# Tail of the GNN edge pipeline: first late message piece moved ahead of the edge counts, and the last two self-feature projection steps moved behind the final message sums

A Trainium2 kernel in raw Bass, reviewed for correctness before it was run.

## The reference

~~~python
import numpy as np
import jax
import jax.numpy as jnp
def _softmax(x, axis=-1):
    return jax.nn.softmax(x, axis=axis)
def _gelu(x):
    return jax.nn.gelu(x, approximate=True)
def _silu(x):
    return jax.nn.silu(x)
def _sigmoid(x):
    return jax.nn.sigmoid(x)
def _layernorm(x, axis=-1, eps=1e-05):
    m = jnp.mean(x, axis=axis, keepdims=True)
    v = jnp.var(x, axis=axis, keepdims=True)
    return (x - m) / jnp.sqrt(v + eps)
def _scatter_add(tgt, idx, src, axis=0):
    return tgt.at[idx].add(src)
def _segment_sum(src, seg, n):
    return jax.ops.segment_sum(src, seg, n)
kernel_name = 'mk_gnn_preln_d1_gnn_r32_7c4d70'
def setup_inputs(seed: int=0):
    np.random.seed(seed)
    _w = jnp.asarray
    def _rec_inputs():
        import jax
        import jax.numpy as jnp
        _gk = jax.random.key(seed)
        x = -0.000202 + 1 * jax.random.normal(jax.random.fold_in(_gk, 1), (3125, 128), jnp.float32)
        _s = jax.random.randint(jax.random.fold_in(_gk, 2), (50000,), 0, 3125, jnp.int32)
        _d = jax.random.randint(jax.random.fold_in(_gk, 3), (50000,), 0, 3125, jnp.int32)
        _loop = jnp.arange(3125, dtype=jnp.int32)
        src = jnp.concatenate([_s, _d, _loop])
        dst = jnp.concatenate([_d, _s, _loop])
        _o = jnp.argsort(dst, stable=True)
        src = src[_o]
        dst = dst[_o]
        edge_attr_3 = -3.57403e-05 + 0.999761 * jax.random.normal(jax.random.fold_in(_gk, 12), (103125, 3), jnp.float32)
        return (x, src, dst, edge_attr_3)
    x, src, dst, edge_attr_3 = _rec_inputs()
    def _L0_gnn_setup():
        import jax, jax.numpy as jnp
        import numpy as np
        N_NODES = 50000
        N_EDGES = 50000
        IN_FEAT = 128
        INTER_DIM = 128
        OUT_FEAT = 128
        EDGE_DIM = 3
        LEAKY_SLOPE = 0.01
        key = jax.random.key(seed)
        k = jax.random.split(key, 7)
        h = jax.random.normal(k[0], (N_NODES, IN_FEAT), dtype=jnp.float32)
        edge_w = jax.random.normal(k[1], (N_EDGES, EDGE_DIM), dtype=jnp.float32)
        W1 = jax.random.normal(k[2], (INTER_DIM, IN_FEAT + EDGE_DIM), dtype=jnp.float32) * 0.1
        W2 = jax.random.normal(k[3], (OUT_FEAT, IN_FEAT + INTER_DIM), dtype=jnp.float32) * 0.1
        b2 = jax.random.normal(k[4], (OUT_FEAT,), dtype=jnp.float32) * 0.01
        src = jax.random.randint(k[5], (N_EDGES,), 0, N_NODES, dtype=jnp.int64) if jax.config.jax_enable_x64 else jax.random.randint(k[5], (N_EDGES,), 0, N_NODES, dtype=jnp.int32)
        dst = jax.random.randint(k[6], (N_EDGES,), 0, N_NODES, dtype=src.dtype)
        return {'h': h, 'edge_w': edge_w, 'W1': W1, 'W2': W2, 'b2': b2, 'src': src, 'dst': dst}
    _L0_gnn_all = _L0_gnn_setup()
    _L0_gnn_in = {k: v for k, v in _L0_gnn_all.items() if k in ('W1', 'W2', 'b2')}
    del _L0_gnn_all
    return {'x': x, 'src': src, 'dst': dst, 'edge_attr_3': edge_attr_3, 'L0_gnn_W1': _L0_gnn_in['W1'], 'L0_gnn_W2': _L0_gnn_in['W2'], 'L0_gnn_b2': _L0_gnn_in['b2']}
def reference(x, src, dst, edge_attr_3, L0_gnn_W1, L0_gnn_W2, L0_gnn_b2):
    import jax
    import jax.numpy as jnp
    def _L0_gnn_ref(h, edge_w, W1, W2, b2, src, dst):
        import jax, jax.numpy as jnp
        import numpy as np
        N_NODES = 50000
        N_EDGES = 50000
        IN_FEAT = 128
        INTER_DIM = 128
        OUT_FEAT = 128
        EDGE_DIM = 3
        LEAKY_SLOPE = 0.01
        n_nodes = h.shape[0]
        m = jnp.concatenate([h[src], edge_w], axis=1)
        t = jax.nn.leaky_relu(m @ W1.T, negative_slope=LEAKY_SLOPE)
        s = jax.ops.segment_sum(t, dst, num_segments=n_nodes)
        deg = jax.ops.segment_sum(jnp.ones((dst.shape[0],), dtype=h.dtype), dst, num_segments=n_nodes)
        h_N = s / jnp.maximum(deg, 1.0)[:, None]
        h_total = jnp.concatenate([h, h_N], axis=1)
        return jax.nn.relu(h_total @ W2.T + b2)
    h = jnp.maximum(_layernorm(x, axis=-1), 0.0)
    x = x + _L0_gnn_ref(h, edge_attr_3, L0_gnn_W1, L0_gnn_W2, L0_gnn_b2, src, dst)
    return x
_drawn_inputs = setup_inputs
def setup_inputs(seed=0):
    import zlib
    import numpy as np
    out = dict(_drawn_inputs(seed))
    spreads = {}
    factors = {'edge_attr_3': 4.252, 'L0_gnn_b2': 8.0}
    for name, (base, spread) in spreads.items():
        noise = np.random.default_rng([zlib.crc32(name.encode()), seed]).standard_normal(out[name].shape)
        drawn = base * np.exp(spread * noise) if base else spread * noise
        out[name] = jnp.asarray(drawn.astype(out[name].dtype))
    for name, factor in factors.items():
        out[name] = (out[name] * factor).astype(out[name].dtype)
    return out
~~~

## The kernel before

This version passed the check below.

Parts that the change does not touch are left out, as marked.

~~~python
import numpy as np
P = 128
NODES, EDGES, EDIM = 3125, 103125, 3
F = 128
SLOPE, EPS = 0.01, 1e-5
TPG = 7
GROUP = TPG * P
GROUPS = -(-EDGES // GROUP)
DMA_TILES = TPG - 1
LAST_TILES = -(-(EDGES - (GROUPS - 1) * GROUP) // P)
assert LAST_TILES < TPG
LAST_STAGED = GROUPS + 1
KE = TPG * EDIM
PAIRS = ((0, 0), (0, 1), (0, 2), (1, 0), (1, 1), (2, 0))
KS = len(PAIRS) * KE
assert KS <= P
LOOPED = 2 * ((GROUPS - 5) // 2)
LATE, LAST = GROUPS - 2, GROUPS - 1
LATE_CUT = 4
LATE_PIECES = ((0, LATE_CUT), (LATE_CUT, TPG))
assert LATE_CUT * F == 512
TILES = -(-NODES // P)
FULL = NODES // P
REST = NODES - FULL * P
TPC = 5
CHUNKS = TILES // TPC
NPAD = TILES * P
WIN = 64
SHIFT = 6
assert NPAD >= NODES + 1 + WIN - 1
BANK = 512
SLOT_CREDIT = 2
def build(nc, x, src_cols, src_last, dst_cols, dst_rows, edge_rows, split_signs, w1a, w1b_rows, w2a, w2b, b2, proj, src_narrow, out):
# ... lines 34 to 37 left out
    ALU, ACT, AX = mybir.AluOpType, mybir.ActivationFunctionType, mybir.AxisListType
    ds = bass.ds
    with ExitStack() as ctx:
        def sb(name, shape, dt=fp32):
            return ctx.enter_context(nc.sbuf_tensor(name, shape, dt))
        def sem(name):
            return ctx.enter_context(nc.semaphore(name))
# ... lines 45 to 81 left out
        ones_b = sb("ones_b", [P, P], bf16)
        sums = sb("sums", [F, 2, NPAD])
        last_i = sb("last_i", [GROUPS, P], i32)
        last_n = sb("last_n", [GROUPS, P], i16)
        src_all = sb("src_all", [P, 2, P], i16)
        node_of = sb("node_of", [P, TILES, P], i16)
        hot_t = sb("hot_t", [P, 2, TILES, P], bf16)
        p_parts = sb("p_parts", [P, TILES, 3, F], bf16)
        degree = sb("degree", [P, TILES])
        inv_degree = sb("inv_degree", [P, TILES])
        p_rest = norm
        res = norm
        def upper(a):
            return a.bitcast(bf16).rearrange("p (f h) -> p f h", h=2)[:, :, 1]
        ps = ctx.enter_context(nc.psum_tensor("ps", [P, 8, BANK], fp32))
        flat = ps[:, :, :].rearrange("p b c -> p (b c)")
        edge_ps = flat[:, 0:DMA_TILES * F]
        last_ps = [ps[:, 2, 0:F], ps[:, 3, 0:F]]
        sum_ps = [flat[:, 4 * BANK:4 * BANK + 2 * WIN], flat[:, 5 * BANK:5 * BANK + 2 * WIN]]
        sum_x = flat[:, 4 * BANK + 2 * P:4 * BANK + 2 * P + 2 * WIN]
        late_x = [flat[:, b * BANK + 3 * P:b * BANK + 3 * P + WIN] for b in (4, 5)]
        low_ps = flat[:, 6 * BANK:6 * BANK + TPG * F]
        count_ps = [ps[:, n, 0:WIN] for n in range(2)]
        count_x = [ps[:, n, WIN:2 * WIN] for n in range(2)]
        degree_cols = ps[:, 1, 4 * WIN:4 * WIN + TILES]
        wide = [flat[:, 2 * b * BANK:2 * b * BANK + TPC * P] for b in range(4)]
        x_in = [sem(f"x_in{c}") for c in range(CHUNKS)]
        rest_zero = sem("rest_zero")
        early, consts = sem("early"), sem("consts")
        w1_in, w2_in, b2_in = sem("w1_in"), sem("w2_in"), sem("b2_in")
        signs_in, w1b_in = sem("signs_in"), sem("w1b_in")
        w_resting, w_ready = sem("w_resting"), sem("w_ready")
        e_resting, split_ready = sem("e_resting"), sem("split_ready")
        src_in, dst_in, dstg_in = sem("src_in"), sem("dst_in"), sem("dstg_in")
        stats_done, mv_done, std_done, rstd_done = sem("stats_done"), sem("mv_done"), sem("std_done"), sem("rstd_done")
        norm_done, turned, h_done = sem("norm_done"), sem("turned"), sem("h_done")
        proj_ps, proj_sb, proj_out = sem("proj_ps"), sem("proj_sb"), sem("proj_out")
        u_ps, u_done, u_biased = sem("u_ps"), sem("u_done"), sem("u_biased")
        span_done, dif_done, trips_done, meta_in, dstf_done = (
            sem("span_done"), sem("dif_done"), sem("trips_done"), sem("meta_in"), sem("dstf_done"))
        narrow_in, narrowed, narrow_out = sem("narrow_in"), sem("narrowed"), sem("narrow_out")
        parts0, parts1, parts2 = sem("parts0"), sem("parts1"), sem("parts2")
        staged = sem("staged")
        pool_tick = sem("pool_tick")
        late_gathered = sem("late_gathered")
        gathered = [sem("gathered0"), sem("gathered1")]
        edge_in = [sem("edge_in0"), sem("edge_in1")]
        src_all_in = [sem("src_all_in0"), sem("src_all_in1")]
        edge_done, filled, picked, last_filled, hott_ready = (
            sem("edge_done"), sem("filled"), sem("picked"), sem("last_filled"), sem("hott_ready"))
        low_done, t_ready, rest_ready, parts_ready, hot_ready = (
            sem("low_done"), sem("t_ready"), sem("rest_ready"), sem("parts_ready"), sem("hot_ready"))
        sums_ready, summed = sem("sums_ready"), sem("summed")
        counts_ready, counted, all_counted = sem("counts_ready"), sem("counted"), sem("all_counted")
        xhot_ready, xsums_ready, xsummed = sem("xhot_ready"), sem("xsums_ready"), sem("xsummed")
        degree_ps, degree_done, inv_done = sem("degree_ps"), sem("degree_done"), sem("inv_done")
        fin_ps, fin_mean, fin_sum, fin_relu, out_done = sem("fin_ps"), sem("fin_mean"), sem("fin_sum"), sem("fin_relu"), sem("out_done")
        U_STEPS = -(-TILES // 4)
        U_BEFORE = 2
        U_EARLY = 2
        U_MIDDLE = 3
        OUT_TILES = BANK // F
        OUT_STEPS = -(-TILES // OUT_TILES)
        assert OUT_STEPS == 7
        def out_tiles(n):
            return n * OUT_TILES, min((n + 1) * OUT_TILES, TILES)
        def out_ps(n):
            lo, hi = out_tiles(n)
            return ps[:, n, 0:(hi - lo) * F].rearrange("p (t f) -> p t f", f=F)
        def on_pool(n):
            return n in (0, 2)
        POOL_RESTS = 4
        rest1 = [sem(f"rest1_{c}") for c in range(CHUNKS)]
        def take_first_part(engine, c):
            tiles = slice(c * TPC, (c + 1) * TPC)
            engine.tensor_tensor(p_rest[:, tiles, :], p_sb[:, tiles, :], p_parts[:, tiles, 0, :], ALU.subtract).then_inc(rest1[c], 1)
        fin_done = [sem(f"fin_done{n}") for n in range(OUT_STEPS)]
        block = ctx.enter_context(nc.Block())
        proj_rows = proj.rearrange("(t p) f -> p t f", p=P)
        out_rows = out[0:FULL * P, :].rearrange("(t p) f -> p t f", p=P)
        x_rows = x[0:FULL * P, :].rearrange("(t p) f -> p t f", p=P)
        @block.sync
        def _(sp):
            for c in range(CHUNKS):
                t1 = min((c + 1) * TPC, FULL)
                sp.dma_start(x_sb[:, c * TPC:t1, :], x_rows[:, c * TPC:t1, :]).then_inc(x_in[c], 16)
            sp.wait_ge(rest_zero, 1)
            sp.dma_start(x_sb[0:REST, FULL, :], x[FULL * P:NODES, :]).then_inc(x_in[CHUNKS - 1], 16)
            sp.dma_start(last_i[:, :], src_last).then_inc(narrow_in, 16)
            sp.dma_start(signs[:, :], split_signs).then_inc(signs_in, 16)
            sp.dma_start(w_raw[:, :], w1b_rows).then_inc(w1b_in, 16)
            sp.dma_start(src_sb[:, :], src_cols).then_inc(src_in, 16)
            for s in range(2):
                sp.dma_start(e_raw[:, s, :], edge_rows[s]).then_inc(edge_in[s], 16)
            sp.dma_start(dst_g[:, :], dst_rows).then_inc(dstg_in, 16)
            sp.dma_start(dst_i[:, :], dst_cols).then_inc(dst_in, 16)
            sp.wait_ge(narrowed, 1)
            sp.dma_start(src_narrow, last_n[:, :]).then_inc(narrow_out, 16)
            sp.wait_ge(narrow_out, 16)
            def load_sources(g, s):
                sp.dma_start(src_all[:, s, :], src_narrow[ds(g, 1), :].to_broadcast([P, P])).then_inc(src_all_in[s], 16)
            load_sources(0, 0)
            load_sources(1, 1)
            for c in range(CHUNKS):
                sp.wait_ge(proj_sb, c + 1)
                sp.dma_start(proj_rows[:, c * TPC:(c + 1) * TPC, :], p_sb[:, c * TPC:(c + 1) * TPC, :]).then_inc(proj_out, 16)
            def load_edges(g, s):
                sp.wait_ge(split_ready, g - 1)
                sp.dma_start(e_raw[:, s, :], edge_rows[ds(g, 1)].rearrange("a k e -> (a k) e")).then_inc(edge_in[s], 16)
            def next_sources(g, s):
                sp.wait_ge(hott_ready, g - 1)
                load_sources(g, s)
            for g in (2, 3):
                load_edges(g, g % 2)
            next_sources(2, 0)
            load_edges(4, 0)
            next_sources(3, 1)
            with sp.Fori(1, LOOPED // 2 + 1) as i:
                for s in (1, 0):
                    load_edges(i * 2 + 4 - s, s)
                    next_sources(i * 2 + 3 - s, 1 - s)
            for g in range(LOOPED + 1, LATE - 2):
                load_edges(g + 4, g % 2)
                next_sources(g + 3, (g + 1) % 2)
            for n in (1, 0, 3, 4, 2, 5, 6):
                sp.wait_ge(fin_done[n], 1)
                lo, hi = out_tiles(n)
                if lo < FULL:
                    sp.dma_start(out_rows[:, lo:min(hi, FULL), :], res[:, lo:min(hi, FULL), :]).then_inc(out_done, 16)
            sp.dma_start(out[FULL * P:NODES, :], res[0:REST, FULL, :]).then_inc(out_done, 16)
            sp.wait_ge(out_done, 16 * (-(-FULL // OUT_TILES) + 1))
        @block.gpsimd
        def _(pool):
# ... lines 215 to 248 left out
            for g in range(LOOPED, LAST):
                gather(g, g % 2, late=g == LATE)
            gather(LAST, LAST % 2, LAST_TILES)
            pool.wait_ge(b2_in, 16)
            for n in range(OUT_STEPS):
                lo, hi = out_tiles(n)
                pool.wait_ge(u_done, n + 1)
                nc.gpsimd.tensor_tensor(u_sb[:, lo:hi, :], u_sb[:, lo:hi, :],
                                        b2_all[:, :].unsqueeze(1).to_broadcast([P, hi - lo, F]), ALU.add).then_inc(u_biased, 1)
            for n in range(OUT_STEPS):
                if on_pool(n):
# ... lines 260 to 265 left out
        def _(act):
# ... lines 267 to 286 left out
            for c in range(CHUNKS):
# ... lines 288 to 295 left out
                nc.scalar.copy(p_parts[:, tiles, 0, :], projected).then_inc(parts0, 1)
            def keep_u(n):
                k = min(4, TILES - 4 * n)
                act.wait_ge(u_ps, n + 1)
                nc.scalar.copy(u_sb[:, 4 * n:4 * n + k, :], ps[:, 2 + n % 2, 0:k * P].rearrange("p (t f) -> p t f", t=k)).then_inc(u_done, 1)
            def fill(g, s):
                act.wait_ge(edge_done, g + 1)
                nc.scalar.copy(ring[:, s, 0:DMA_TILES, :].rearrange("p t f -> p (t f)"), edge_ps).then_inc(filled, 1)
            def fill_last(g, s):
                act.wait_ge(picked, g + 1)
                nc.scalar.copy(ring[:, s, DMA_TILES, :], last_ps[s]).then_inc(last_filled, 1)
            def low(g, s, uses):
                act.wait_ge(last_filled, g + 1)
                act.wait_ge(gathered[s], uses * 16 * DMA_TILES)
                if not (isinstance(g, int) and g == 0):
                    act.wait_ge(t_ready, g)
                nc.scalar.mul(low_ps, ring[:, s].rearrange("p t f -> p (t f)"), SLOPE).then_inc(low_done, 1)
            def late_low(n):
                s, (lo, hi) = LATE % 2, LATE_PIECES[n]
                if n == 0:
                    act.wait_ge(late_gathered, 16 * LATE_CUT)
                else:
                    act.wait_ge(last_filled, LATE + 1)
                    act.wait_ge(gathered[s], LATE // 2 * 16 * DMA_TILES + 16 * (DMA_TILES - LATE_CUT))
                act.wait_ge(t_ready, LATE)
                nc.scalar.mul(low_ps[:, lo * F:hi * F], ring[:, s, lo:hi].rearrange("p t f -> p (t f)"), SLOPE).then_inc(low_done, 1)
            def last_low(g, s, uses):
                act.wait_ge(gathered[s], (uses - 1) * 16 * DMA_TILES + 16 * LAST_TILES)
                act.wait_ge(t_ready, g)
                nc.scalar.mul(low_ps[:, 0:LAST_TILES * F], ring[:, s, 0:LAST_TILES].rearrange("p t f -> p (t f)"),
                              SLOPE).then_inc(low_done, 1)
            def refill(g, s):
                act.wait_ge(t_ready, g - 1)
                fill(g, s)
            fill(0, 0)
            for c in range(CHUNKS):
                second_part(c)
            fill(1, 1)
            fill_last(0, 0)
            act.wait_ge(parts0, CHUNKS)
            low(0, 0, 1)
            act.wait_ge(trips_done, 2)
            act.dma_start(meta[:, :, :], trips[:, :]).then_inc(meta_in, 16)
            refill(2, 0)
            fill_last(1, 1)
            with act.Fori(0, LOOPED // 2) as i:
                low(i * 2 + 1, 1, i + 1)
                refill(i * 2 + 3, 1)
                fill_last(i * 2 + 2, 0)
                low(i * 2 + 2, 0, i + 2)
                refill(i * 2 + 4, 0)
                fill_last(i * 2 + 3, 1)
            for g in range(LOOPED + 1, LATE):
                low(g, g % 2, g // 2 + 1)
                if g + 1 == LATE:
                    fill_last(g + 1, (g + 1) % 2)
                refill(g + 2, g % 2)
                if g + 1 < LATE:
                    fill_last(g + 1, (g + 1) % 2)
            for n in range(U_BEFORE):
                keep_u(n)
            for n in range(len(LATE_PIECES)):
                late_low(n)
            for n in range(U_BEFORE, U_STEPS):
                keep_u(n)
            last_low(LAST, LAST % 2, LAST // 2 + 1)
            act.wait_ge(inv_done, 1)
            for n in range(OUT_STEPS):
                act.wait_ge(fin_ps, n + 1)
                for t in range(*out_tiles(n)):
                    part = out_ps(n)[:, t % OUT_TILES, :]
                    nc.scalar.mul(part, part, inv_degree[:, t:t + 1]).then_inc(fin_mean, 1)
        @block.vector
        def _(dve):
            def normalize(c):
                tiles = slice(c * TPC, (c + 1) * TPC)
                dve.wait_ge(std_done, c + 1)
                nc.vector.reciprocal(rstd[:, tiles], std[:, tiles]).then_inc(rstd_done, 1)
                dve.wait_ge(rstd_done, c + 1)
                for t in range(c * TPC, (c + 1) * TPC):
                    nc.vector.tensor_scalar(norm[:, t, :], x_sb[:, t, :], mv[:, t, 0:1], rstd[:, t:t + 1],
                                            ALU.subtract, ALU.mult).then_inc(norm_done, 1)
            for c in range(CHUNKS):
                dve.wait_ge(x_in[c], 32 if c == CHUNKS - 1 else 16)
                for t in range(c * TPC, (c + 1) * TPC):
                    nc.vector.bn_stats(stats[:, t, :], x_sb[:, t, :]).then_inc(stats_done, 1)
                dve.wait_ge(stats_done, (c + 1) * TPC)
                for t in range(c * TPC, (c + 1) * TPC):
                    last = nc.vector.bn_aggr(mv[:, t, :], stats[:, t, :])
                last.then_inc(mv_done, 1)
                if c >= 1:
                    normalize(c - 1)
                if c == 1:
                    dve.wait_ge(narrow_in, 16)
                    nc.vector.tensor_copy(last_n[:, :], last_i[:, :]).then_inc(narrowed, 1)
            normalize(CHUNKS - 1)
            def stage(g, s):
                nc.vector.tensor_copy(idx[:, s, :], src_sb[:, ds(g * TPG, TPG)]).then_inc(staged, 1)
            def split_w(step):
                before, after, done = ((w_raw, w_rest, w_resting), (w_rest, w_split, w_ready))[step]
                if step > 0:
                    dve.wait_ge(w_resting, 1)
                nc.vector.scalar_tensor_tensor(after[:, :], upper(before[:, :]), signs[:, 2 + step:3 + step], before[:, :],
                                               ALU.mult, ALU.add).then_inc(done, 1)
            def split_edges(g, s, uses, step):
                if step == 0:
                    dve.wait_ge(edge_in[s], uses * 16)
                    before, after, done = e_raw, e_rest, e_resting
                else:
                    dve.wait_ge(e_resting, g + 1)
                    before, after, done = e_rest, e_split, split_ready
                nc.vector.scalar_tensor_tensor(after[:, s, :], upper(before[:, s, :]), signs[:, step:step + 1], before[:, s, :],
                                               ALU.mult, ALU.add).then_inc(done, 1)
            dve.wait_ge(signs_in, 16)
            dve.wait_ge(w1b_in, 16)
            split_w(0)
            split_edges(0, 0, 1, 0)
            split_w(1)
            split_edges(0, 0, 1, 1)
            dve.wait_ge(src_in, 16)
            stage(0, 0)
            stage(1, 1)
            def rest_part(c):
                dve.wait_ge(turned, c + 1)
                dve.wait_ge(proj_sb, c + 1)
                dve.wait_ge(parts0, c + 1)
                take_first_part(nc.vector, c)
# ... lines 423 to 466 left out
            at_reg = dve.alloc_register("at_reg")
            def leaky_parts(low_count, s, lo=0, hi=TPG, between=lambda step: None):
                msgs, whole, rest, least = (
                    a[:, s, lo:hi].rearrange("p t f -> p (t f)") for a in (ring, t_sb, t_rest, t_low))
                dve.wait_ge(low_done, low_count)
                nc.vector.tensor_tensor(whole, msgs, low_ps[:, lo * F:hi * F], ALU.max).then_inc(t_ready, 1)
                between(0)
                dve.wait_ge(t_ready, low_count)
# ... lines 475 to 489 left out
                        dve.wait_ge(summed, added)
                        dve.wait_ge(xsums_ready, extras)
                        add(at).then_inc(xsummed, 1)
                        dve.wait_ge(xsummed, extras)
            def least_node(g):
                return dve.value_load(meta[0:1, ds(g, 1), 0], min_val=0, max_val=NODES)
            def prepare_next(g, s, uses, sources=True):
                following = least_node(g + 1)
                one_hot(hot[:, 1 - s], g + 1, following).then_inc(hot_ready, 1)
                dve.reg_mov(base_reg, following)
                if sources:
                    dve.wait_ge(picked, g + 2)
                    one_hot_sources(g + 3, 1 - s, uses)
            def group(g, s, uses, full=True):
                base = dve.snap(base_reg, min_val=0, max_val=NODES)
                more = windows_beyond(g)
                dve.wait_ge(sums_ready, g + SLOT_CREDIT - 1)
                def between(step):
                    if step == 0:
                        stage(g + 2, s)
                        if full:
                            dve.wait_ge(edge_done, g + 3)
                    if full:
                        split_edges(g + 4, s, uses[1], step)
                leaky_parts(g + 1, s, between=between)
                dve.wait_ge(sums_ready, g + SLOT_CREDIT)
                dve.wait_ge(summed, g + SLOT_CREDIT - 1)
                accumulate(sum_ps[1 - s], dve.snap(prev_reg, min_val=0, max_val=NODES)).then_inc(summed, 1)
                extra_windows(g, base, more, g + SLOT_CREDIT, lambda at: accumulate(sum_x, at))
                dve.reg_mov(prev_reg, base)
                prepare_next(g, s, uses[0], full)
            def before_parts(step):
                if step == 0:
                    stage(2, 0)
                    dve.wait_ge(picked, 1)
                    one_hot_sources(2, 0, 2)
                    dve.wait_ge(edge_done, 3)
                split_edges(4, 0, 3, step)
            leaky_parts(1, 0, between=before_parts)
            dve.wait_ge(dstf_done, 1)
            dve.wait_ge(meta_in, 16)
            dve.wait_ge(consts, 4)
            dve.sem_inc(summed, SLOT_CREDIT)
            base = least_node(0)
            one_hot(hot[:, 0], 0, base).then_inc(hot_ready, 1)
            dve.reg_mov(extra_reg, 0)
            extra_windows(0, base, windows_beyond(0), SLOT_CREDIT, lambda at: accumulate(sum_x, at))
            dve.reg_mov(prev_reg, base)
            prepare_next(0, 0, 2)
            with dve.Fori(0, LOOPED // 2) as i:
                group(i * 2 + 1, 1, (i + 3, i + 3))
                group(i * 2 + 2, 0, (i + 3, i + 4))
            ends = {g: (least_node(g), windows_beyond(g)) for g in (LATE, LAST)}
            for g in range(LOOPED + 1, LATE):
                group(g, g % 2, ((g + 3) // 2 + 1, (g + 4) // 2 + 1), full=g + 4 < GROUPS)
            dve.wait_ge(sums_ready, LATE + SLOT_CREDIT)
            dve.wait_ge(summed, LATE - 1 + SLOT_CREDIT)
            accumulate(sum_ps[LAST % 2], dve.snap(prev_reg, min_val=0, max_val=NODES)).then_inc(summed, 1)
            one_hot(hot[:, LAST % 2], LAST, ends[LAST][0]).then_inc(hot_ready, 1)
            dve.wait_ge(summed, LATE + SLOT_CREDIT)
            for n, g in enumerate((LATE, LAST)):
                dve.wait_ge(counts_ready, n + 1)
                if n > 0:
                    dve.wait_ge(counted, n)
                add_row(1, count_ps[n], ends[g][0]).then_inc(counted, 1)
                dve.wait_ge(counted, n + 1)
                extra_windows(g, *ends[g], LATE + SLOT_CREDIT, lambda at: add_row(1, count_x[n], at))
            dve.sem_inc(all_counted, 1)
            for n, (lo, hi) in enumerate(LATE_PIECES):
                leaky_parts(LATE + 1 + n, LATE % 2, lo, hi)
            leaky_parts(LAST + 2, LAST % 2, 0, LAST_TILES)
            dve.wait_ge(degree_ps, 1)
            nc.vector.tensor_scalar(degree[:, :], degree_cols, 1.0, None, ALU.max).then_inc(degree_done, 1)
            dve.wait_ge(degree_done, 1)
            nc.vector.reciprocal(inv_degree[:, :], degree[:, :]).then_inc(inv_done, 1)
            for g in (LATE, LAST):
                extra_windows(g, *ends[g], g + SLOT_CREDIT, lambda at: add_row(0, late_x[g % 2], at))
                dve.wait_ge(sums_ready, g + 1 + SLOT_CREDIT)
                dve.wait_ge(summed, g + SLOT_CREDIT)
                add_row(0, sum_ps[g % 2][:, 0:WIN], ends[g][0]).then_inc(summed, 1)
            for n in range(OUT_STEPS + 1):
                if n > 0 and not on_pool(n - 1):
                    tiles = slice(*out_tiles(n - 1))
                    dve.wait_ge(fin_sum, n)
                    nc.vector.scalar_tensor_tensor(res[:, tiles, :], u_sb[:, tiles, :], 0.0, x_sb[:, tiles, :],
                                                   ALU.max, ALU.add).then_inc(fin_done[n - 1], 1)
                if n < OUT_STEPS:
                    whole = u_sb[:, slice(*out_tiles(n)), :]
                    dve.wait_ge(fin_mean, min((n + 1) * OUT_TILES, TILES))
                    dve.wait_ge(u_biased, n + 1)
                    nc.vector.tensor_tensor(whole, out_ps(n), whole, ALU.add).then_inc(fin_sum, 1)
        @block.tensor
        def _(pe):
            def turn(c):
                if c >= 2:
                    pe.wait_ge(h_done, c - 1)
                for j in range(TPC):
                    t = c * TPC + j
                    pe.wait_ge(norm_done, t + 1)
                    last = nc.tensor.transpose(wide[c % 2][:, j * P:(j + 1) * P], norm[:, t, :], ident[:, :])
                last.then_inc(turned, 1)
            pe.wait_ge(early, 3)
            turn(0)
            pe.wait_ge(w1_in, 16)
            for c in range(CHUNKS):
                if c + 1 < CHUNKS:
                    turn(c + 1)
                pe.wait_ge(h_done, c + 1)
                if c >= 2:
                    pe.wait_ge(proj_sb, c - 1)
                    pe.wait_ge(parts0, c - 1)
                for j in range(TPC):
                    t = c * TPC + j
                    last = nc.tensor.matmul(wide[2 + c % 2][:, j * P:(j + 1) * P], h_t[:, t * P:(t + 1) * P], w1a_sb[:, :],
                                            start=True, stop=True)
                last.then_inc(proj_ps, 1)
            def edge_part(s, whole=True):
                attributes, diag = upper(e_split[:, s, :]), upper(w_split[:, :])
                if whole:
                    nc.tensor.matmul(last_ps[s], attributes, diag[:, DMA_TILES * F:TPG * F], start=True, stop=False)
                for lo, hi in ((0, BANK), (BANK, DMA_TILES * F)):
                    last = nc.tensor.matmul(edge_ps[:, lo:hi], attributes, diag[:, lo:hi], start=True, stop=True)
                last.then_inc(edge_done, 1)
            def pick(s, arriving=False):
                for part in range(3):
                    if arriving:
                        pe.wait_ge((parts0, parts1, parts2)[part], CHUNKS)
                    for c in range(TILES):
                        last = nc.tensor.matmul(last_ps[s], hot_t[:, s, c, :], p_parts[:, c, part, :],
                                                start=False, stop=(c == TILES - 1 and part == 2))
                last.then_inc(picked, 1)
            def own_part(n):
                if n >= 2:
                    pe.wait_ge(u_done, n - 1)
# ... lines 624 to 645 left out
            pe.wait_ge(consts, 3)
            def message_sums(dst, s, one_hots, lo=0, hi=TPG, tiles=TPG):
                for t in range(lo, hi):
                    parts = (upper(t_sb[:, s, t, :]), upper(t_rest[:, s, t, :]), t_low[:, s, t, :])
                    for n, part in enumerate(parts):
                        last = nc.tensor.matmul(dst[:, 0:WIN], part, one_hots[:, t, :],
                                                start=(t == 0 and n == 0), stop=(t == tiles - 1 and n == 2))
                return last
            def edge_counts(dst, one_hots, tiles=TPG):
                for t in range(tiles):
                    last = nc.tensor.matmul(dst, ones_b[:, :], one_hots[:, t, :], start=(t == 0), stop=(t == tiles - 1))
                return last
            def both(dst, s, one_hots):
                message_sums(dst, s, one_hots)
                return edge_counts(dst[:, WIN:2 * WIN], one_hots)
            extra_reg = pe.alloc_register("pe_extra_reg")
            pe.reg_mov(extra_reg, 0)
            def windows_beyond(g):
                return pe.value_load(meta[0:1, ds(g, 1), 1], min_val=0, max_val=NODES >> SHIFT)
            def extra_windows(more, products):
                with pe.If(more > 0):
                    with pe.Fori(0, more):
                        pe.reg_add(extra_reg, extra_reg, 1)
                        extras = pe.snap(extra_reg)
                        pe.wait_ge(xhot_ready, extras)
                        products().then_inc(xsums_ready, 1)
            def group(g, s):
                more = windows_beyond(g)
                pe.wait_ge(summed, g + SLOT_CREDIT - 1)
                pe.wait_ge(hot_ready, g + 1)
                pe.wait_ge(parts_ready, g + 1)
                both(sum_ps[s], s, hot[:, s]).then_inc(sums_ready, 1)
                extra_windows(more, lambda: both(sum_x, s, hot_x))
            def next_edges(g, s, whole=True):
                pe.wait_ge(filled, g)
                if whole:
                    pe.wait_ge(last_filled, g - 1)
                pe.wait_ge(split_ready, g + 1)
                edge_part(s, whole)
            def next_pick(g, s):
                pe.wait_ge(hott_ready, g + 1)
                pick(s)
            next_edges(3, 1)
            next_pick(2, 0)
            group(0, 0)
            with pe.Fori(0, LOOPED // 2) as i:
                for s in (1, 0):
                    next_edges(i * 2 + 5 - s, 1 - s)
                    next_pick(i * 2 + 4 - s, s)
                    group(i * 2 + 2 - s, s)
            more = {g: windows_beyond(g) for g in (LATE, LAST)}
            for g in range(LOOPED + 1, LATE - 1):
                next_edges(g + 3, (g + 1) % 2, whole=g + 3 < LAST)
                next_pick(g + 2, g % 2)
                group(g, g % 2)
            pe.wait_ge(last_filled, LAST)
            pe.wait_ge(w2_in, 32)
            for n in range(U_EARLY):
                own_part(n)
            group(LATE - 1, LAST % 2)
            for n in range(U_EARLY, U_MIDDLE):
                own_part(n)
            pe.wait_ge(filled, GROUPS)
            for n, (g, tiles) in enumerate(((LATE, TPG), (LAST, LAST_TILES))):
                pe.wait_ge(hot_ready, g + 1)
                edge_counts(count_ps[n], hot[:, g % 2], tiles).then_inc(counts_ready, 1)
                extra_windows(more[g], lambda: edge_counts(count_x[n], hot_x, tiles))
            for n in range(U_MIDDLE, U_STEPS):
                own_part(n)
            pe.wait_ge(all_counted, 1)
            for t in range(TILES):
                last = nc.tensor.transpose(degree_cols[:, t:t + 1], sums[0:1, 1, t * P:(t + 1) * P], ident[0:1, 0:1])
            last.then_inc(degree_ps, 1)
            steps = 0
            for g, pieces in ((LATE, LATE_PIECES), (LAST, ((0, LAST_TILES),))):
                s, tiles = g % 2, pieces[-1][1]
                for lo, hi in pieces:
                    steps += 1
                    pe.wait_ge(parts_ready, LATE + steps)
                    last = message_sums(sum_ps[s], s, hot[:, s], lo, hi, tiles)
                last.then_inc(sums_ready, 1)
                extra_windows(more[g], lambda: message_sums(late_x[s], s, hot_x, 0, tiles, tiles))
            pe.wait_ge(summed, GROUPS + SLOT_CREDIT)
            pe.wait_ge(inv_done, 1)
            for n in range(OUT_STEPS):
                for t in range(*out_tiles(n)):
                    last = nc.tensor.matmul(out_ps(n)[:, t % OUT_TILES, :], sums[:, 0, t * P:(t + 1) * P], w2b_sb[:, :],
                                            start=True, stop=True)
                last.then_inc(fin_ps, 1)
def kernel(x, src, dst, edge_attr_3, L0_gnn_W1, L0_gnn_W2, L0_gnn_b2):
    import concourse.bacc as bacc
    from concourse import mybir
    from concourse.bass_utils import run_bass_kernel_spmd
    x, src, dst, edge = (np.asarray(a) for a in (x, src, dst, edge_attr_3))
    w1, w2, b2 = (np.asarray(a) for a in (L0_gnn_W1, L0_gnn_W2, L0_gnn_b2))
    src_pad = np.zeros((LAST_STAGED + 1) * GROUP, src.dtype)
    src_pad[:EDGES] = src
    dst_pad = np.full(GROUPS * GROUP, NODES, dst.dtype)
    dst_pad[:EDGES] = dst
    edge_pad = np.zeros((GROUPS * GROUP, EDIM), edge.dtype)
    edge_pad[:EDGES] = edge
    edge_rows = edge_pad.reshape(GROUPS, TPG, P, EDIM).transpose(0, 1, 3, 2).reshape(GROUPS, KE, P)
    w1b_rows = np.zeros((KE, TPG * F), w1.dtype)
    for t in range(TPG):
        w1b_rows[t * EDIM:(t + 1) * EDIM, t * F:(t + 1) * F] = w1[:, F:].T
    signs = np.zeros((KS, 4), np.float32)
    for n, (e, w) in enumerate(PAIRS):
        signs[n * KE:(n + 1) * KE] = [-(e > 0), -(e > 1), -(w > 0), -(w > 1)]
    arrays = {
        "x": x,
        "src_cols": np.ascontiguousarray(src_pad.reshape(-1, P).T),
        "src_last": np.ascontiguousarray(src_pad[:GROUPS * GROUP].reshape(GROUPS, TPG, P)[:, TPG - 1]),
        "dst_cols": np.ascontiguousarray(dst_pad.reshape(-1, P).T),
        "dst_rows": dst_pad.reshape(GROUPS, GROUP),
        "edge_rows": np.tile(edge_rows, (1, len(PAIRS), 1)),
        "split_signs": signs,
        "w1a": np.ascontiguousarray(w1[:, :F].T),
        "w1b_rows": np.tile(w1b_rows, (len(PAIRS), 1)),
        "w2a": np.ascontiguousarray(w2[:, :F].T),
        "w2b": np.ascontiguousarray(w2[:, F:].T),
        "b2": b2.reshape(1, F),
    }
    nc = bacc.Bacc("TRN2", target_bir_lowering=False, num_devices=1)
    args = [nc.dram_tensor(k, a.shape, mybir.dt.from_np(a.dtype), kind="ExternalInput").ap() for k, a in arrays.items()]
    proj = nc.dram_tensor("proj", (NPAD, F), mybir.dt.float32, kind="Internal").ap()
    src_narrow = nc.dram_tensor("src_narrow", (GROUPS, P), mybir.dt.int16, kind="Internal").ap()
    out = nc.dram_tensor("out", (NODES, F), mybir.dt.float32, kind="ExternalOutput").ap()
    build(nc, *args, proj, src_narrow, out)
    result = run_bass_kernel_spmd(nc, [arrays], core_ids=[0])
    return result.results[0]["out"]
~~~

## The change

The change shortens the critical path at the end of the edge loop. The Vector engine splits the first four tiles of group `LATE` before it handles the edge counts, so `last_low` and the late message sums can start sooner. The self-feature projection steps from `U_AFTER` onward leave that path: the Tensor engine computes them after the last message sums, while the Vector engine adds those sums. The Scalar engine evacuates them after `last_low`.

~~~diff
--- before.py
+++ after.py
@@ -138,8 +138,9 @@
         fin_ps, fin_mean, fin_sum, fin_relu, out_done = sem("fin_ps"), sem("fin_mean"), sem("fin_sum"), sem("fin_relu"), sem("out_done")
         U_STEPS = -(-TILES // 4)
         U_BEFORE = 2
         U_EARLY = 2
+        U_AFTER = 5
         U_MIDDLE = 3
         OUT_TILES = BANK // F
         OUT_STEPS = -(-TILES // OUT_TILES)
         assert OUT_STEPS == 7
@@ -355,11 +356,13 @@
             for n in range(U_BEFORE):
                 keep_u(n)
             for n in range(len(LATE_PIECES)):
                 late_low(n)
-            for n in range(U_BEFORE, U_STEPS):
+            for n in range(U_BEFORE, U_AFTER):
                 keep_u(n)
             last_low(LAST, LAST % 2, LAST // 2 + 1)
+            for n in range(U_AFTER, U_STEPS):
+                keep_u(n)
             act.wait_ge(inv_done, 1)
             for n in range(OUT_STEPS):
                 act.wait_ge(fin_ps, n + 1)
                 for t in range(*out_tiles(n)):
@@ -546,18 +549,18 @@
             dve.wait_ge(summed, LATE - 1 + SLOT_CREDIT)
             accumulate(sum_ps[LAST % 2], dve.snap(prev_reg, min_val=0, max_val=NODES)).then_inc(summed, 1)
             one_hot(hot[:, LAST % 2], LAST, ends[LAST][0]).then_inc(hot_ready, 1)
             dve.wait_ge(summed, LATE + SLOT_CREDIT)
+            leaky_parts(LATE + 1, LATE % 2, *LATE_PIECES[0])
             for n, g in enumerate((LATE, LAST)):
                 dve.wait_ge(counts_ready, n + 1)
                 if n > 0:
                     dve.wait_ge(counted, n)
                 add_row(1, count_ps[n], ends[g][0]).then_inc(counted, 1)
                 dve.wait_ge(counted, n + 1)
                 extra_windows(g, *ends[g], LATE + SLOT_CREDIT, lambda at: add_row(1, count_x[n], at))
             dve.sem_inc(all_counted, 1)
-            for n, (lo, hi) in enumerate(LATE_PIECES):
-                leaky_parts(LATE + 1 + n, LATE % 2, lo, hi)
+            leaky_parts(LATE + 2, LATE % 2, *LATE_PIECES[1])
             leaky_parts(LAST + 2, LAST % 2, 0, LAST_TILES)
             dve.wait_ge(degree_ps, 1)
             nc.vector.tensor_scalar(degree[:, :], degree_cols, 1.0, None, ALU.max).then_inc(degree_done, 1)
             dve.wait_ge(degree_done, 1)
@@ -709,9 +712,9 @@
             for n, (g, tiles) in enumerate(((LATE, TPG), (LAST, LAST_TILES))):
                 pe.wait_ge(hot_ready, g + 1)
                 edge_counts(count_ps[n], hot[:, g % 2], tiles).then_inc(counts_ready, 1)
                 extra_windows(more[g], lambda: edge_counts(count_x[n], hot_x, tiles))
-            for n in range(U_MIDDLE, U_STEPS):
+            for n in range(U_MIDDLE, U_AFTER):
                 own_part(n)
             pe.wait_ge(all_counted, 1)
             for t in range(TILES):
                 last = nc.tensor.transpose(degree_cols[:, t:t + 1], sums[0:1, 1, t * P:(t + 1) * P], ident[0:1, 0:1])
@@ -724,8 +727,10 @@
                     pe.wait_ge(parts_ready, LATE + steps)
                     last = message_sums(sum_ps[s], s, hot[:, s], lo, hi, tiles)
                 last.then_inc(sums_ready, 1)
                 extra_windows(more[g], lambda: message_sums(late_x[s], s, hot_x, 0, tiles, tiles))
+            for n in range(U_AFTER, U_STEPS):
+                own_part(n)
             pe.wait_ge(summed, GROUPS + SLOT_CREDIT)
             pe.wait_ge(inv_done, 1)
             for n in range(OUT_STEPS):
                 for t in range(*out_tiles(n)):
~~~

## The check

The check is the build for the chip, then a run in the instruction-level simulator with its race detector on. The run must end, and the outputs must be finite and agree with the reference within bounds. The ways it can end:

A. it passes
B. a data race: two accesses to the same memory (SBUF, PSUM or DRAM) that nothing orders, a PSUM bank conflict among them
C. a semaphore race: a wait that different increments can meet, or an increment or clear that is not ordered with a wait and can change what the wait sees
D. deadlock or hang: instructions wait on each other for ever, whether the build finds the cycle, the simulator stops, or the run times out
E. NaN or inf turns up in an output or on the way
F. wrong values: finite, but they differ from the reference by more than the check allows
G. a read of memory that was never written or still holds another tile's data, or an access out of bounds
H. the build refuses the kernel: no space, an operand or instruction that the hardware rules do not allow, or a check of the builder such as low-precision accumulation
I. the chip stops the program with an error

## The review, before the run

Constants: `GROUPS` = 116, `LATE` = 114, `LAST` = 115, `LAST_TILES` = 1, `TILES` = 25, `U_STEPS` = `OUT_STEPS` = 7. Steps 5 and 6 of `own_part`/`keep_u` are the ones that move late.

**Banks 2 and 3 at the end (least trusted).** `keep_u(n)` reads `ps[:, 2 + n % 2, 0:k * P]`. Step 5 therefore reads all of bank 3, and step 6 reads columns 0:128 of bank 2. The output loop reuses these banks: `out_ps(2)` is bank 2 and `out_ps(3)` is bank 3, both 512 columns wide.

Before the change, `keep_u(5)` and `keep_u(6)` preceded `last_low` in Scalar program order. The chain `last_low` → `low_done` 117 → `leaky_parts(LAST + 2, ...)` → `inv_done`/`summed` → PE therefore covered them without an explicit wait.

After the change, both copies follow `last_low`, so `low_done` 117 says nothing about them. Of the remaining PE waits, these come closest to covering them:
- `own_part(6)` waits `u_done` 5, which covers `keep_u(0)` to `keep_u(4)` only.
- `pe.wait_ge(summed, GROUPS + SLOT_CREDIT)` is raised by Vector. Vector's last knowledge of Scalar is `low_done` 117.
- `pe.wait_ge(inv_done, 1)` is also from Vector, behind `degree_ps`, and does not involve these copies.

No wait for `u_done` 6 or 7 stands before the output matmuls. Pool waits on `u_done` and raises `u_biased`, but only Vector consumes that, after `fin_mean`. Scalar's own `fin_ps` wait orders Scalar after PE, not PE after the copies. The write of `out_ps(2)` is thus unordered with the read in `keep_u(6)`, and `out_ps(3)` with `keep_u(5)`.

In likely timing the copies win. Eight output matmuls for banks 0 and 1 come first, so values would probably be right. The ordering is still only luck, and a race detector that follows semaphores should report it. The Trainium skill's PSUM page says a TensorE write beside a ScalarE read of one bank and quadrant is not arbitrated.

**Other output banks.** Banks 0 and 1 are released by `all_counted` and `inv_done`. Banks 4 and 5 are released by `summed` 118. Bank 6 is released because its last Vector read precedes `inv_done`. These are safe.

**Early `leaky_parts(LATE + 1, ...)`.** It overwrites slot 0 of `t_sb`, `t_rest` and `t_low`, last read by PE group 112. Vector has already passed `dve.wait_ge(sums_ready, LATE + SLOT_CREDIT)`, the same wait that precedes consuming group 113, so group 112 is finished. Extra windows of earlier groups were drained through `xsums_ready`. Safe.

**`low_ps`.** Piece 0 reads columns 0:512 (bank 6), while `late_low(1)` writes bank 7. `last_low` rewrites columns 0:128 only after `t_ready` 115, which piece 0's `max` raises. Safe, and only earlier than before.

**Deadlock.** Early piece 0 waits `low_done` 115. That needs `keep_u(0)` and `keep_u(1)`, whose projections PE issues before group 113, plus `late_gathered`; none depends on the counts. `last_low` sits behind `keep_u(4)`, which needs `own_part(4)`, and PE issues that before `pe.wait_ge(all_counted, 1)`. `own_part(5)` waits `u_done` 4 and `own_part(6)` waits 5, both already on their way. No cycle.

**Counts.** `low_done` and `t_ready` targets remain 115, 116, 117 in program order. `u_ps` and `u_done` still reach 7. `counts_ready` and `xhot_ready` keep their order on both engines. Each of these semaphores is still raised only by compute instructions of one engine, so no wait can be met by a different increment.

**Banks 2 and 3 between projections.** `own_part(5)` reuses bank 3 after `keep_u(3)`, and `own_part(6)` reuses bank 2 after `keep_u(4)`. Covered by `pe.wait_ge(u_done, n - 1)`.

**Shapes, dtypes, numerics.** The same instructions run with the same slices; only their order changes. Each of the seven `u_sb` steps is still written before Pool adds the bias to it.

Chances: A 14%, B 80%, C 1%, D 2%, E 0.5%, F 1%, G 0.5%, H 0.5%, I 0.5%.

Forecast: B

## The result

The version failed with a data race.

~~~text
PsumBankConflict: PSUM bank conflict (core 0): Activation READ(ps) and the earlier PE WRITE(ps) both use PSUM bank 2, partitions 0-31, and nothing orders them: the earlier instruction is PE instruction #12305 and engine Activation is only synchronized with PE instructions through #12296. Two engines may not access one 2048-byte PSUM bank within the same 32-partition quadrant at the same time, reads included and whether or not their bytes overlap (here partitions 0-127 on PE and 0-127 on Activation): the bank is one single-ported RAM per partition and the hardware does not arbitrate. On trn2 the NEFF runs to completion and NRT reports TRAINIUM_NC_ERROR_TYPE_PSUM_COLLISION (NRT_EXEC_COMPLETED_WITH_ERR, code 1004), a colliding read can return corrupted data and a colliding Activation or DVE write is mostly dropped; measured for every pairing of a PE write, an Activation read or write and a DVE read or write in one block, clean across quadrants and across banks. Order the two with a semaphore wait, or put them on different banks. (neuron-cc's scheduler fences such pairs, in a pass concourse does not run; Tile serializes the accesses to each PSUM bank.)
Prior Instruction I-3054 :  PE Matmult out=[dt.float32@ps_set+1024:[[4096, 128], [1, 128]]] in=[dt.float32@w2b_sb_set:[[128, 128], [1, 128]], dt.float32@sums_set+1024:[[6400, 128], [1, 128]]] start_tensor_calc=True stop_tensor_calc=True tile_size=(128, 128) tile_position=(0, 0) 
Current Instruction I-591 : ACT TensorCopy wait:S[u_ps]>=7 out=[dt.float32@u_sb_set+3072:[[3200, 128], [1, 128]]] in=[dt.float32@ps_set+1024:[[4096, 128], [1, 128]]]  update:S[u_done]++1
~~~

## The repair

A later version passed the same check. Against the failing version:

~~~diff
--- before.py
+++ after.py
@@ -727,18 +727,20 @@
                     pe.wait_ge(parts_ready, LATE + steps)
                     last = message_sums(sum_ps[s], s, hot[:, s], lo, hi, tiles)
                 last.then_inc(sums_ready, 1)
                 extra_windows(more[g], lambda: message_sums(late_x[s], s, hot_x, 0, tiles, tiles))
             for n in range(U_AFTER, U_STEPS):
                 own_part(n)
             pe.wait_ge(summed, GROUPS + SLOT_CREDIT)
             pe.wait_ge(inv_done, 1)
             for n in range(OUT_STEPS):
+                if n == 2:
+                    pe.wait_ge(u_done, U_STEPS)
                 for t in range(*out_tiles(n)):
                     last = nc.tensor.matmul(out_ps(n)[:, t % OUT_TILES, :], sums[:, 0, t * P:(t + 1) * P], w2b_sb[:, :],
                                             start=True, stop=True)
                 last.then_inc(fin_ps, 1)
 def kernel(x, src, dst, edge_attr_3, L0_gnn_W1, L0_gnn_W2, L0_gnn_b2):
     import concourse.bacc as bacc
     from concourse import mybir
     from concourse.bass_utils import run_bass_kernel_spmd
     x, src, dst, edge = (np.asarray(a) for a in (x, src, dst, edge_attr_3))
~~~

## Why

The fault is a missing order between the last two Scalar copies out of PSUM and the output matmuls that reuse their banks.

`keep_u(n)` reads `ps[:, 2 + n % 2, 0:k * P]`, so step 5 reads bank 3 and step 6 reads bank 2. The output loop writes `out_ps(n)` to bank n, so its steps 2 and 3 rewrite those banks.

Before the change, every `keep_u` stood ahead of `last_low` in Scalar program order. PE could not finish the last message sums without the data behind `last_low`. That chain (`low_done` 117, Vector's split, `parts_ready`) therefore also told PE that all the copies were done. No line stated this order.

The change puts `for n in range(U_AFTER, U_STEPS): keep_u(n)` after `last_low`. The chain no longer covers steps 5 and 6. Of the waits that PE still makes before the output matmuls, these come closest to covering them:
- `pe.wait_ge(u_done, n - 1)` in `own_part(6)` asks for 5, which covers `keep_u(0)` to `keep_u(4)`.
- `pe.wait_ge(summed, GROUPS + SLOT_CREDIT)` and `pe.wait_ge(inv_done, 1)` are raised by Vector, whose last knowledge of Scalar is `low_done` 117.

The tool's operands fit this exactly. The copy waits `S[u_ps]>=7` and writes `u_sb_set+3072`. Since 3072 = 24 · 128, this is `keep_u(6)`, tile 24. The matmul reads `sums_set+1024`, which is tile 8, the first tile of `out_ps(2)`. Both touch `ps_set+1024`, and 1024 = 2 · 512, so this is bank 2. Both cover columns 0:128, so they share the same bytes.

The numbering agrees if `u_ps` 7 sits on PE #12296 and the waits are not counted. Steps 0 and 1 then give eight matmuls, #12297 to #12304, and tile 8 is #12305.

The repair adds `pe.wait_ge(u_done, U_STEPS)` at `n == 2`. In the code shown, `u_done` is raised only by `keep_u`, in order, so 7 means that all seven copies have completed. One wait therefore frees bank 2 and bank 3, and the later steps inherit it in PE order.

This cures the fault, because it is a real edge from the read to the write. Steps 0 and 1 use banks that `keep_u` never reads and may still overlap the copies. The wait cannot close a cycle. The copies need only `u_ps`, which PE has already raised, and `last_low`, on which PE's earlier `parts_ready` wait already depends.

The early `leaky_parts(LATE + 1, ...)` on Vector plays no part, and the repair leaves it alone. The moved `own_part` loop is not itself the missing order. The Scalar move has to accompany it, because otherwise `last_low` would wait behind copies whose products come after message sums that need `last_low`.

The run stopped at bank 2. That bank 3 had the same gap is read from the code, and the report does not show it. The output values of the failing version are not shown either.

## On a chip

It could do harm on a chip. The Trainium skill's PSUM page says that a TensorE write meeting a ScalarE read in one bank and quadrant is not arbitrated, raises `PSUM_COLLISION` and can return wrong data to the reader. By the code, a matmul that lands first also replaces the very bytes `keep_u(6)` has yet to read, so tile 24 of `u_sb` would be wrong; how the two fall in time on a chip is not shown.

## The review in hindsight

The review was right, in both letter and cause. The deciding step was to ask what `low_done` 117 still proves once the copies stand behind `last_low`. It then listed the remaining PE waits that could have covered the copies and found that "No wait for `u_done` 6 or 7 stands before the output matmuls."

One remark was thinly supported: "In likely timing the copies win." Its only ground was that eight matmuls come first, with no times given, and the tool lists the PE write as the earlier instruction and the copy as the current one. The review gave both column ranges in bank 2 but did not spell out that tile 8 of the output and tile 24 of `keep_u(6)` occupy the same columns 0:128. If the matmul goes first, this is an overwrite of unread data as well as a bank conflict. `out_ps(2)` starts at column 0, and `keep_u(6)` has k = 1, so the code showed it. The forecast did not rest on the remark.

## What to carry to other kernels

When an instruction is moved past another on the same engine, list every bank or buffer whose reuse was ordered only because the moved one came first. A semaphore raised by the instruction it now follows no longer proves that it has completed. For each PSUM bank reused by a later phase, find the wait on the completion of each other engine's last access to it, read or write, and if it was implied by a longer chain, state it at the first reuse.
